# A change to a kernel

A Trainium2 kernel in raw Bass for eight cores. Each change is traced through the code before it is run; then its result is given, and at the end why.

## The inputs

From the reference program:

~~~python
kernel_name = 'mk_seq_postln_d1_jaxref_1024_66a343'
def setup_inputs(seed: int = 0):
    np.random.seed(seed)
    _w = jnp.asarray
    def _L0_attn_setup():
        import jax, jax.numpy as jnp
        import numpy as np
        B, N, D, H, BS = (4, 4096, 1024, 16, 64)
        key = jax.random.key(seed)
        ks = jax.random.split(key, 5)
        s = 0.02
        w = lambda k: jax.random.normal(k, (D, D), dtype=jnp.float32) * s
        return {'x': jax.random.normal(ks[0], (B, N, D), dtype=jnp.float32), 'Wq': w(ks[1]), 'bq': jnp.zeros((D,), jnp.float32), 'Wk': w(ks[2]), 'bk': jnp.zeros((D,), jnp.float32), 'Wv': w(ks[3]), 'bv': jnp.zeros((D,), jnp.float32), 'Wo': w(ks[4]), 'bo': jnp.zeros((D,), jnp.float32), 'global_indices': jnp.array([0, N // BS - 1], dtype=jnp.int32)}
    _L0_attn_in = _L0_attn_setup()
    def _L0_ffn_setup():
        import jax, jax.numpy as jnp
        import numpy as np
        B, S, D, H, E, K = (4, 2048, 1024, 4096, 4, 2)
        key = jax.random.key(seed)
        ks = jax.random.split(key, 7)
        s1 = 1.0 / np.sqrt(D)
        s2 = 1.0 / np.sqrt(H)
        return {'x': jax.random.normal(ks[0], (B, S, D), jnp.float32), 'w1': jax.random.uniform(ks[1], (E, D, H), jnp.float32, -s1, s1), 'b1': jax.random.uniform(ks[2], (E, H), jnp.float32, -s1, s1), 'w2': jax.random.uniform(ks[3], (E, H, D), jnp.float32, -s2, s2), 'b2': jax.random.uniform(ks[4], (E, D), jnp.float32, -s2, s2), 'wr': jax.random.uniform(ks[5], (D, E), jnp.float32, -s1, s1), 'br': jax.random.uniform(ks[6], (E,), jnp.float32, -s1, s1)}
    _L0_ffn_in = _L0_ffn_setup()
    _d = {
        "L0_attn_x": _L0_attn_in["x"],
        "L0_attn_Wq": _L0_attn_in["Wq"],
        "L0_attn_bq": _L0_attn_in["bq"],
        "L0_attn_Wk": _L0_attn_in["Wk"],
        "L0_attn_bk": _L0_attn_in["bk"],
        "L0_attn_Wv": _L0_attn_in["Wv"],
        "L0_attn_bv": _L0_attn_in["bv"],
        "L0_attn_Wo": _L0_attn_in["Wo"],
        "L0_attn_bo": _L0_attn_in["bo"],
        "L0_attn_global_indices": _L0_attn_in["global_indices"],
        "L0_ffn_w1": _L0_ffn_in["w1"],
        "L0_ffn_b1": _L0_ffn_in["b1"],
        "L0_ffn_w2": _L0_ffn_in["w2"],
        "L0_ffn_b2": _L0_ffn_in["b2"],
        "L0_ffn_wr": _L0_ffn_in["wr"],
        "L0_ffn_br": _L0_ffn_in["br"],
    }
    _x0 = _d["L0_attn_x"]
    _d["L0_attn_x"] = jax.random.normal(jax.random.fold_in(jax.random.key(seed), 1), (16, 2048, 1024), dtype=_x0.dtype)
    del _x0
    return _d
~~~

## The kernel

This version passes the check below. Parts that the changes do not touch are left out, as marked.

~~~python
from contextlib import ExitStack
import numpy as np
import concourse.bass as bass
import concourse.mybir as mybir
from concourse.bass_utils import run_bass_kernel_spmd
F32 = mybir.dt.float32
BF16 = mybir.dt.bfloat16
U32 = mybir.dt.uint32
AF = mybir.ActivationFunctionType
ALU = mybir.AluOpType
AX = mybir.AxisListType
N_CORES = 8
B_CORE = 2
SEQ = 2048
D = 1024
NH = 16
DH = 64
BS = 64
NB = SEQ // BS
E = 4
HID = 4096
TOK = B_CORE * SEQ
NPR = 8
NCH = SEQ // 128
NBLK = TOK // 128
TILE = 512
NFULL, NHALF = 14, 7
ORDER = ("F",) * NFULL + ("H",) * NHALF
NT = len(ORDER)
NQ = [4 if o == "F" else 2 for o in ORDER]
QC = [sum(NQ[:j]) for j in range(NT + 1)]
CS_HC = (1, 3, 4, 6, 7)
CAP = TOK
VT = 40
GROUPS = ((0, 8), (8, 8), (16, 8), (24, 6), (30, 2))
XLD = [(kind, NCH * b + c) for b in range(B_CORE) for kind in "wo" for c in range(NCH)]
XIDX = {key: i for i, key in enumerate(XLD)}
TRASH = 512
SEMS = (
    "const", "vi", "cst_ld", "bo_ld", "bvb_ld", "wv_ld", "wo_ld", "wqk_ld0", "wqk_ld1",
    "xt_ld0", "xt_ld1", "xt_ld2", "xt_ld3", "bq8", "init_st", "wrb_ld", "rp_ld", "won_ld", "sm3", "wo_ps", "wow", "xws", "lg_ps", "lg_rd",
    "pp_ps0", "pp_ps1", "pp_ev0", "pp_ev1", "vg_cp", "g_cp", "gq_cp",
    "s_ps", "mx", "exp", "t_ps", "pt_ev", "pv_ps", "rz", "nrm", "ctx",
    "rmx", "rrz",
    "ct_ps", "ct_ev", "o_ps", "r_add", "bst", "agg", "lnv", "rstd", "nmr", "x1",
    "xr_ld0", "xr_ld1", "xr_ld2", "bo_s", "bo3", "cvt", "acc_st0", "acc_st1", "acc_st2", "xs_st0", "xs_st1",
# ... lines 47 to 55 left out
def build_program(g_gather, g_keep):
    NK = len(g_keep)
    nc = bass.Bass("TRN2", target_bir_lowering=False)
    def hbm(name, shape, dt, kind="Internal"):
        return nc.dram_tensor(name, shape, dt, kind=kind).ap()
    IN = "ExternalInput"
# ... lines 62 to 87 left out
    S = {n: es.enter_context(nc.semaphore(n)) for n in SEMS}
    def sb(es_, name, shape, dtype):
        return es_.enter_context(nc.sbuf_tensor(name, shape, dtype))
    def psum(name, shape, dtype):
        return es.enter_context(nc.psum_tensor(name, shape, dtype))
    ident = sb(es, "ident", [128, 128], BF16)
# ... lines 94 to 123 left out
    es_a = ExitStack()
    wv = sb(es_a, "wv_sb", [128, 8 * D], BF16)
    wqk = [sb(es_a, f"wqk_sb{i}", [128, 2 * D], BF16) for i in range(2)]
    xT = sb(es_a, "xT_sb", [128, 8 * SEQ], BF16)
    kT = [sb(es_a, f"kT{i}", [128, SEQ], BF16) for i in range(2)]
    V = sb(es_a, "V", [128, NCH * NH * 65], BF16)
    qT = [sb(es_a, f"qT{i}", [128, SEQ], BF16) for i in range(2)]
    wo = sb(es_a, "wo_sb", [128, 8 * D], BF16)
    ctx = sb(es_a, "ctx", [128, NCH * D], BF16)
    kTg = [sb(es_a, f"kTg{i}", [128, 128], BF16) for i in range(2)]
    qTg = [sb(es_a, f"qTg{i}", [128, 128], BF16) for i in range(2)]
    vg = sb(es_a, "vg", [128, NH * 65], BF16)
    bv_b = sb(es_a, "bv_b", [128, D], BF16)
    bo3 = sb(es_a, "bo3", [128, D], BF16)
    bqk = sb(es_a, "bqk_sb", [128, 16], F32)
    bq8 = sb(es_a, "bq8", [128, 8], F32)
    nmx = [sb(es_a, f"nmx{i}", [128, 4], F32) for i in range(3)]
    rzt = sb(es_a, "rzt", [128, 4], F32)
    rmx4 = sb(es_a, "rmx4", [128, 4], F32)
    rnmx = sb(es_a, "rnmx", [128, 2], F32)
    rrzt = sb(es_a, "rrzt", [128, 1], F32)
    ctxT = [sb(es_a, f"ctxT{i}", [128, D], BF16) for i in range(2)]
    xr = [sb(es_a, f"xr{i}", [128, D], F32) for i in range(3)]
    xb16 = [sb(es_a, f"xb16_{i}", [128, D], BF16) for i in range(2)]
    junk = sb(es_a, "junk", [128, D], BF16)
    with ExitStack() as e1:
        P = [sb(e1, f"P{i}", [128, 640], BF16) for i in range(3)]
        PT = [sb(e1, f"PT{i}", [128, 640], BF16) for i in range(2)]
        P_row = sb(e1, "P_row", [128, SEQ], BF16)
        PT_row = sb(e1, "PT_row", [128, SEQ], BF16)
        ntmp = [sb(e1, f"ntmp{i}", [128, 256], F32) for i in range(2)]
    es_a.close()
    wr_b = wv.bitcast(F32)
    won = ctx[:, 8 * D:16 * D]
# ... lines 158 to 187 left out
    psP = [psum("psP0", [128, 512], F32), psum("psP1", [128, 512], F32)]
    psPb = [t.bitcast(BF16) for t in psP]
    psS = psum("psS", [128, 2048], F32)
    psT = psum("psT", [128, 1024], BF16)
    psV = psum("psV", [128, 512], F32)
    gateF = tab.bitcast(F32)
    ddF = dd.bitcast(F32)
    NPAIRS = NPR * B_CORE
    RANKS_AT = {}
    for g, (k0, nb) in enumerate(GROUPS):
        RANKS_AT.setdefault(min(k0 + nb, k0 - k0 % NCH + NCH - 1), []).append(g)
    def n_acc(i):
        return sum(1 for j in range(i % 3, i + 1, 3) if XLD[j][0] == "o")
    def next_rows(j, hf, q):
        n2 = NQ[j + 1] if j + 1 < NT else 0
        at = NQ[j] * hf + q
        return [q2 for q2 in range(n2) if max(0, 2 * NQ[j] - 1 - n2 + q2) == at]
    R1_STEP = {3: 0, 4: 1, 5: 2, 6: 3}
    R2_STEP = {7: 0, 8: 1, 9: 2, 10: 3}
    RT_STEP = {12: 0, 13: 1}
    RV_STEP = 15
    POS = {}
    nbank = [0, 0]
    def put(key, bank):
        POS[key] = (bank, nbank[bank])
        nbank[bank] += 1
    def kq_in_pair(n):
        return (n + 1) % NPR != 0
    def kq_part(n, c):
        m, s = (n + 1, c - 2) if c >= 2 else (n, c + 14)
        if m % NPR == 0 or m >= NPAIRS:
            return None
        return m, (s // 2) % 4, s // 8, s % 2
    def put_kq(n):
        for tt in range(4):
            put(("k", n, tt), 0)
            put(("q", n, tt), 1)
    def put_v(b):
        for c in range(NCH):
            put(("v", b, c, 0), 0)
            put(("v", b, c, 1), 1)
# ... lines 229 to 255 left out
    def kq_col(t, which, dc):
        return wqk[t % 2][:, 1024 * which + 128 * dc:1024 * which + 128 * dc + 128]
    def vcol(c, h):
        return V[:, (NH * c + h) * 65:(NH * c + h) * 65 + 65]
    glob = set(g_keep)
    def plain_parts(c):
        keep = [g for g in (2 * c, 2 * c + 1) if g not in glob]
        if len(keep) == 2:
            return 0, 128
        if len(keep) == 0:
            return None
        return (0, 64) if keep[0] % 2 == 0 else (64, 128)
# ... lines 268 to 283 left out
        def load_x(i):
            if i >= 3:
                kind, k = XLD[i - 3]
                if kind == "w":
                    sp.wait_ge(S["xws"], E * (k + 1))
                else:
                    sp.wait_ge(S[f"acc_st{i % 3}"], 32 * n_acc(i - 3))
            k = XLD[i][1]
            sp.dma_start(xr[i % 3][:, :], x_h[128 * k:128 * k + 128, :]).then_inc(S[f"xr_ld{i % 3}"], 16)
# ... lines 293 to 344 left out
    def run_gpsimd(gp):
        def load_wqk(n):
            if n >= 2:
                for w in range(2):
                    bank, m = POS[("kq"[w], n - 2, 3)]
                    gp.wait_ge(S[f"pp_ps{bank}"], m + 1)
            gp.dma_start(wqk[n % 2][:, :], wqk_h[n % NPR]).then_inc(S[f"wqk_ld{n % 2}"], 16)
        def load_xT(b):
            for t in range(4):
                gp.dma_start(xT[:, 4096 * t:4096 * t + 4096], xT_h[b][t]).then_inc(S[f"xt_ld{t}"], 16)
        load_wqk(0)
        load_xT(0)
        gp.dma_start(wv[:, :], wv_h).then_inc(S["wv_ld"], 16)
        gp.dma_start(bv_b[:, :], bv_h.partition_broadcast(128)).then_inc(S["bvb_ld"], 16)
        gp.memset(ones_bf[:, :], 1.0)
        gp.memset(ones32[:, :], 1.0)
        gp.memset(ident[:, :], 0.0)
        gp.memset(epsc[:, :], 1e-5)
        gp.memset(mcar[:, :], 0.0)
        gp.memset(mcar_bf[:, :], 0.0)
        for e in range(E):
            gp.memset(wts4[:, e:e + 1], float(E - e))
            gp.memset(ebase[:, e:e + 1], float(CAP * e))
        gp.memset(V[:, :].rearrange("p (c k) -> p c k", k=65)[:, :, 64:65], 1.0)
# ... lines 369 to 379 left out
        gp.memset(bo3[:, :], 0.0)
        gp.memset(vinit, 0).then_inc(S["vi"], 1)
        gp.wait_ge(S["vi"], 1)
        gp.iota(vinit.rearrange("p (t q w) -> p t q w", q=4, w=2)[:, :, :, 0], [[0, VT], [128, 4]],
                base=TOK, channel_multiplier=1).then_inc(S["vi"], 1)
        gp.affine_select(out=ident[:, :], in_=ident[:, :], compare_op=ALU.not_equal, fill=1.0,
                         base=0, pattern=[[-1, 128]], channel_multiplier=1)
        gp.affine_select(out=ltri[:, :], in_=ones_bf[:, :], compare_op=ALU.is_gt, fill=0.0,
                         base=0, pattern=[[1, 128]], channel_multiplier=-1).then_inc(S["const"], 1)
        jobs = [(w, s, k, e) for e in range(E) for k in range(8)
                for w, s in ((w1_h, w1s), (w2_h, w2s))]
        def cast(i):
            src, dst, k, e = jobs[i]
            gp.dma_start(dst[k][128 * e:128 * e + 128, :],
                         src[k][128 * e:128 * e + 128, :]).then_inc(S["cast0" if e == 0 else "castr"], 16)
        load_wqk(1)
        gp.dma_start(won, won_h).then_inc(S["won_ld"], 16)
        gp.dma_start(wo[:, :], wo_h).then_inc(S["wo_ld"], 16)
        for b in range(B_CORE):
            for pr in range(NPR):
# ... lines 400 to 403 left out
                if pr == NPR - 1 and b + 1 < B_CORE:
# ... lines 405 to 407 left out
                    gp.wait_ge(S["xws"], E * NCH * (b + 1))
                    gp.dma_start(wv[:, :], wv_h).then_inc(S["wv_ld"], 16)
                for i in range(4):
                    cast(4 * n + i)
# ... lines 412 to 418 left out
        def load_tab(j):
            gp.indirect_dma_start(tab[:, 2 * QC[j]:2 * QC[j + 1]], None, vt8 if NQ[j] == 4 else vt4,
                                  bass.IndirectOffsetOnAxis(ap=vidx[:, j:j + 1], axis=0)).then_inc(S["tab_ld"], 16)
        def load_rows(j):
            gp.wait_ge(S["tab_ld"], 16 * (j + 1))
            if j:
                gp.wait_ge(S["ft_ps"], QC[j])
            for q in range(NQ[j]):
                t = 2 * (QC[j] + q)
                gp.indirect_dma_start(xg[:, D * q:D * q + D], None, xs,
                                      bass.IndirectOffsetOnAxis(ap=tab[:, t:t + 1], axis=0)
                                      ).then_inc(S["xg_ld"], 16)
        def load_b1(j):
            if j:
                gp.wait_ge(S["h_act"], 32 * (j - 1) + 1)
            gp.indirect_dma_start(b1g[j % 2][:, :], None, b1_h,
                                  bass.IndirectOffsetOnAxis(ap=widx[:, j:j + 1], axis=0)).then_inc(S["b1_ld"], 16)
        def load_w(dst, srcs, sem, k, j):
            gp.indirect_dma_start(dst[:, 4096 * k:4096 * k + 4096], None, srcs[k],
                                  bass.IndirectOffsetOnAxis(ap=wnew[:, j:j + 1], axis=0),
                                  bounds_check=last_w, oob_is_err=False).then_inc(S[f"{sem}{k}"], 16)
# ... lines 440 to 489 left out
    def run_tensor(pe):
        pe.wait_ge(S["const"], 1)
        def claim(key):
            bank, m = POS[key]
            if m:
                pe.wait_ge(S[f"pp_ev{bank}"], m)
            return bank
        def kq_half(n, tt, which, half):
# ... lines 498 to 507 left out
            if half:
                mm.then_inc(S[f"pp_ps{bank}"], 1)
        def kq_tile(n, tt, which):
            kq_half(n, tt, which, 0)
            kq_half(n, tt, which, 1)
        def v_tile(b, c, half):
            bank = claim(("v", b, c, half))
            if c == 0 and half == 0:
                pe.wait_ge(S["wv_ld"], 16 * (b + 1))
            for dc in range(8):
                o = 4096 * (c // 4) + 512 * dc + 128 * (c % 4)
                mm = pe.matmul(psP[bank][:, :], xT[:, o:o + 128],
                               wv[:, D * dc + 512 * half:D * dc + 512 * half + 512], start=dc == 0, stop=dc == 7)
            mm.then_inc(S[f"pp_ps{bank}"], 1)
        def scores(n, c):
            G = 16 * n + c
            if c == 0:
                bank, m = POS[("k", n, 3)]
                pe.wait_ge(S[f"pp_ev{bank}"], m + 1)
                pe.wait_ge(S["g_cp"], n + 1)
            if c % 4 == 0:
                bank, m = POS[("q", n, c // 4)]
                pe.wait_ge(S[f"pp_ev{bank}"], m + 1)
            if c == 0:
                if n == NPR:
                    pe.wait_ge(S["r_add"], 2 * NCH)
            if G >= 2:
                pe.wait_ge(S["exp"], G - 1)
            lo, hi = (64 * (2 * c - 1)) % SEQ, (64 * (2 * c + 2)) % SEQ
            for u in range(2):
                o = 1024 * (G % 2) + 512 * u
                pe.matmul(psS[:, o + 64:o + 192], qT[n % 2][64 * u:64 * u + 64, 128 * c:128 * c + 128],
                          kT[n % 2][64 * u:64 * u + 64, 128 * c:128 * c + 128], start=True, stop=False)
            for u in range(2):
                o = 1024 * (G % 2) + 512 * u
                pe.matmul(psS[0:64, o:o + 64], qT[n % 2][64 * u:64 * u + 64, 128 * c:128 * c + 64],
                          kT[n % 2][64 * u:64 * u + 64, lo:lo + 64], start=False, stop=False)
                pe.matmul(psS[64:128, o:o + 64], qT[n % 2][64 * u:64 * u + 64, 128 * c + 64:128 * c + 128],
                          kT[n % 2][64 * u:64 * u + 64, hi:hi + 64], start=False, stop=False)
            for u in range(2):
                o = 1024 * (G % 2) + 512 * u
                mm = pe.matmul(psS[:, o + 192:o + 320], qT[n % 2][64 * u:64 * u + 64, 128 * c:128 * c + 128],
                               kTg[n % 2][64 * u:64 * u + 64, :], start=False, stop=True)
            mm.then_inc(S["s_ps"], 1)
        def turn(n, c):
            G = 16 * n + c
            pe.wait_ge(S["exp"], G + 1)
            if G:
                pe.wait_ge(S["pt_ev"], G)
            if c == 0 and n == NPR:
                pe.wait_ge(S["ct_ev"], NCH)
            for u in range(2):
                p = P[G % 3][:, 320 * u:320 * u + 320]
                o = 320 * u
                pe.matmul(psT[:, o:o + 128], p[:, 64:192], ident[:, :], start=True, stop=True, is_transpose=True)
                pe.matmul(psT[64:128, o + 128:o + 192], p[0:64, 0:64], ident[0:64, 0:64], start=True, stop=True,
                          is_transpose=True)
                pe.matmul(psT[0:64, o + 128:o + 192], p[64:128, 0:64], ident[64:128, 64:128], start=True, stop=True,
                          is_transpose=True)
                mm = pe.matmul(psT[:, o + 192:o + 320], p[:, 192:320], ident[:, :], start=True, stop=True,
                               is_transpose=True)
            mm.then_inc(S["t_ps"], 1)
        def values(n, c):
            G = 16 * n + c
            pe.wait_ge(S["pt_ev"], G + 1)
            if G:
                pe.wait_ge(S["nrm"], G)
            if c == 0:
                pe.wait_ge(S["vg_cp"], n // NPR + 1)
                if n == NPR:
                    pe.wait_ge(S["rt_i"], 2)
                    pe.wait_ge(S["lg_rd"], NCH)
            for u in range(2):
                h = 2 * (n % NPR) + u
                t = PT[G % 2][:, 320 * u:320 * u + 320]
                o = 130 * u
                cl, ch = (c - 1) % NCH, (c + 1) % NCH
                pe.matmul(psV[:, o:o + 65], t[:, 0:128], vcol(c, h), start=u == 0, stop=False)
                pe.matmul(psV[64:128, o:o + 65], t[0:64, 128:192], vcol(ch, h)[0:64, :], start=False, stop=False)
                pe.matmul(psV[0:64, o:o + 65], t[64:128, 128:192], vcol(cl, h)[64:128, :], start=False, stop=False)
                mm = pe.matmul(psV[:, o + 65:o + 130], t[:, 192:320], vg[:, 65 * h:65 * h + 65], start=False,
                               stop=u == 1)
            mm.then_inc(S["pv_ps"], 1)
        def row_scores(n, i, j, again):
            bank = claim((("r1", "r2")[again], n, i, j))
            if again == 0 and j == 0 and i == 0:
                pe.wait_ge(S["gq_cp"], n + 1)
            for u in range(2):
                mm = pe.matmul(psP[bank][64 * u:64 * u + 64, :], qTg[n % 2][64 * u:64 * u + 64, 64 * i:64 * i + 64],
                               kT[n % 2][64 * u:64 * u + 64, 512 * j:512 * j + 512], start=True, stop=True)
            mm.then_inc(S[f"pp_ps{bank}"], 1)
        def row_turn(n, i, half):
            bank = claim(("rt", n, i, half))
            for j in (2 * half, 2 * half + 1):
                bank2, m2 = POS[("r2", n, i, j)]
                pe.wait_ge(S[f"pp_ev{bank2}"], m2 + 1)
            for j in range(8):
                ci = 8 * half + j
                mm = pe.matmul(psPb[bank][:, 128 * j:128 * j + 128], P_row[:, 128 * ci:128 * ci + 128],
                               ident[:, :], start=True, stop=True, is_transpose=True)
            mm.then_inc(S[f"pp_ps{bank}"], 1)
        def row_values(n, i):
            bank = claim(("rv", n, i))
            for half in range(2):
                bank2, m2 = POS[("rt", n, i, half)]
                pe.wait_ge(S[f"pp_ev{bank2}"], m2 + 1)
            for u in range(2):
                for ci in range(16):
                    mm = pe.matmul(psP[bank][64 * u:64 * u + 64, 0:65],
                                   PT_row[:, 128 * ci + 64 * u:128 * ci + 64 * u + 64],
                                   vcol(ci, 2 * (n % NPR) + u), start=ci == 0, stop=ci == 15)
            mm.then_inc(S[f"pp_ps{bank}"], 1)
        def ctx_turn(k):
            b, c = k // NCH, k % NCH
            if c == 0:
                pe.wait_ge(S["ctx"], 128 * (b + 1))
                pe.wait_ge(S["pt_ev"], 128 * (b + 1))
                if NK:
                    bank, m = POS[("rv", NPR * b + NPR - 1, NK - 1)]
# ... lines 627 to 629 left out
            for f in range(8):
                mm = pe.matmul(psT[:, 128 * f:128 * f + 128], ctx[:, D * c + 128 * f:D * c + 128 * f + 128],
                               ident[:, :], start=True, stop=True, is_transpose=True)
            mm.then_inc(S["ct_ps"], 1)
        def out_proj(k):
            c = k % NCH
# ... lines 636 to 676 left out
        for tt in range(4):
# ... lines 678 to 742 left out
        def rows_turn(j, q):
            pe.wait_ge(S["xg_ld"], 16 * QC[j + 1])
            if QC[j] + q:
                pe.wait_ge(S["ft_ev"], QC[j] + q)
            else:
                pe.wait_ge(S["ct_ev"], NBLK)
            for dc in range(8):
                mm = pe.matmul(psT[:, 128 * dc:128 * dc + 128], xg[:, D * q + 128 * dc:D * q + 128 * dc + 128],
                               ident[:, :], start=True, stop=True, is_transpose=True)
            mm.then_inc(S["ft_ps"], 1)
        for q in range(NQ[0]):
            rows_turn(0, q)
        for j in range(NT):
# ... lines 756 to 759 left out
            for hc in range(32):
# ... lines 761 to 765 left out
                for dc in range(8):
                    o = 4096 * (hc // 4) + 512 * dc + 128 * (hc % 4)
                    mm = pe.matmul(psS[:, 512 * (m % 4):512 * (m % 4) + w], w1sb[:, o:o + 128],
                                   xTf[:, TILE * dc:TILE * dc + w], start=dc == 0, stop=dc == 7)
                mm.then_inc(S["h_ps"], 1)
            for hf in range(2):
                for q in range(NQ[j]):
# ... lines 773 to 775 left out
                    for hc in range(32):
# ... lines 777 to 780 left out
                        mm = pe.matmul(psP[s % 2][:, :], hT[:, TILE * hc + 128 * q:TILE * hc + 128 * q + 128],
                                       w2sb[:, 16384 * hf + 512 * hc:16384 * hf + 512 * hc + 512],
                                       start=hc == 0, stop=hc == 31)
                    mm.then_inc(S["y_ps"], 1)
                    for q2 in next_rows(j, hf, q):
                        rows_turn(j + 1, q2)
# ... lines 787 to 789 left out
        for half in range(2):
            pe.matmul(psS[:, 512 * half:512 * half + 512], ones32[:, :], cacc[:, 512 * half:512 * half + 512],
                      start=True, stop=False)
            pe.matmul(psS[:, 512 * half:512 * half + 512], ones32[0:E, :], b2sb[0:E, 512 * half:512 * half + 512],
                      start=False, stop=True).then_inc(S["cs_ps"], 1)
    def run_scalar(ac):
        def q_evac(n, tt):
            bank, m = POS[("q", n, tt)]
            ac.wait_ge(S[f"pp_ps{bank}"], m + 1)
            if n == 0 and tt == 0:
                ac.wait_ge(S["bq8"], 1)
            ac.activation(qT[n % 2][:, 512 * tt:512 * tt + 512], psP[bank][:, :], AF.Identity,
                          bias=bq8[:, n % NPR:n % NPR + 1], scale=0.125).then_inc(S[f"pp_ev{bank}"], 1)
        def soft(n, c):
            G = 16 * n + c
            ac.wait_ge(S["mx"], G + 1)
            if G >= 3:
                ac.wait_ge(S["t_ps"], G - 2)
            for u in range(2):
                o = 1024 * (G % 2) + 512 * u
                ac.activation(P[G % 3][:, 320 * u:320 * u + 192], psS[:, o:o + 192], AF.Exp,
                              bias=nmx[G % 3][:, u:u + 1])
                a = ac.activation(P[G % 3][:, 320 * u + 192:320 * u + 320], psS[:, o + 192:o + 320], AF.Exp,
                                  bias=nmx[G % 3][:, 2 + u:3 + u])
            a.then_inc(S["exp"], 1)
        def turned(n, c):
            G = 16 * n + c
            ac.wait_ge(S["t_ps"], G + 1)
            if G >= 2:
                ac.wait_ge(S["pv_ps"], G - 1)
            ac.activation(PT[G % 2][:, :], psT[:, 0:640], AF.Copy).then_inc(S["pt_ev"], 1)
        def row_soft(n, i, j):
            R = NK * n + i
            if j == 0:
                ac.wait_ge(S["rmx"], R + 1)
                if R:
                    before = (n, i - 1) if i else (n - 1, NK - 1)
                    for half in range(2):
                        bank, m = POS[("rt", *before, half)]
                        ac.wait_ge(S[f"pp_ps{bank}"], m + 1)
            bank, m = POS[("r2", n, i, j)]
            ac.wait_ge(S[f"pp_ps{bank}"], m + 1)
            ac.activation(P_row[:, 512 * j:512 * j + 512], psP[bank][:, :], AF.Exp,
                          bias=rnmx[:, R % 2:R % 2 + 1]).then_inc(S[f"pp_ev{bank}"], 1)
        ac.wait_ge(S["cst_ld"], 32)
        for tt in range(4):
            q_evac(0, tt)
        for b in range(B_CORE):
# ... lines 838 to 856 left out
            def ctx_turned(k):
                ac.wait_ge(S["ct_ps"], k + 1)
                if k >= 2:
                    ac.wait_ge(S["o_ps"], 2 * (k - 1))
                ac.activation(ctxT[k % 2][:, :], psT[:, :], AF.Copy).then_inc(S["ct_ev"], 1)
            ctx_turned(NCH * b)
            for c in range(NCH):
# ... lines 864 to 881 left out
                for g in RANKS_AT.get(k, ()):
                    ac.wait_ge(S["rt_d"], g + 1)
                    ac.activation(rts[5][:, 0:GROUPS[g][1]], rts[4][:, 0:GROUPS[g][1]], AF.Exp).then_inc(S["rt_e"], 1)
        ac.wait_ge(S["b1a_ld"], 16)
        ac.activation(gb1a[:, :], b1a[:, :], AF.Gelu).then_inc(S["gb1a"], 1)
        for j in range(NT):
# ... lines 888 to 892 left out
            for hc in range(32):
# ... lines 894 to 897 left out
                ac.activation(hT[:, TILE * hc:TILE * hc + w], psS[:, 512 * (m % 4):512 * (m % 4) + w], AF.Gelu,
                              bias=b1g[j % 2][:, hc:hc + 1]).then_inc(S["h_act"], 1)
        for half in range(2):
            ac.wait_ge(S["cs_ps"], half + 1)
            ac.activation(csum[:, 512 * half:512 * half + 512], psS[:, 512 * half:512 * half + 512],
                          AF.Copy).then_inc(S["cs_ev"], 1)
        for k in range(NBLK):
            i = k % 2
            ac.wait_ge(S["t_agg"], k + 1)
            ac.activation(mv[i][:, 2:3], mv[i][:, 1:2], AF.Ln, bias=epsc[:, :]).then_inc(S["t_ln"], 1)
            ac.wait_ge(S["t_ln"], k + 1)
            ac.activation(mv[i][:, 2:3], mv[i][:, 2:3], AF.Exp, scale=-0.5).then_inc(S["t_rs"], 1)
            ac.wait_ge(S["t_nm"], k + 1)
            ac.activation(tb[k][:, :], tb[k][:, :], AF.Identity, bias=mv[i][:, 3:4],
                          scale=mv[i][:, 2:3]).then_inc(S["t_y"], 1)
    def run_vector(v):
        n_rt = 0
        def k_evac(n, tt):
            bank, m = POS[("k", n, tt)]
            v.wait_ge(S[f"pp_ps{bank}"], m + 1)
            v.tensor_scalar(kT[n % 2][:, 512 * tt:512 * tt + 512], psP[bank][:, :],
                            bqk[:, 8 + n % NPR:9 + n % NPR], None, ALU.add).then_inc(S[f"pp_ev{bank}"], 1)
        def gq_copies(n):
            bank, m = POS[("q", n, 3)]
            v.wait_ge(S[f"pp_ev{bank}"], m + 1)
            for i, g in enumerate(g_keep):
                cp = v.tensor_copy(qTg[n % 2][:, 64 * i:64 * i + 64], qT[n % 2][:, 64 * g:64 * g + 64])
            cp.then_inc(S["gq_cp"], 1)
        def g_copies(n):
            bank, m = POS[("k", n, 3)]
            v.wait_ge(S[f"pp_ev{bank}"], m + 1)
            for i, g in enumerate(g_gather):
                cp = v.tensor_copy(kTg[n % 2][:, 64 * i:64 * i + 64], kT[n % 2][:, 64 * g:64 * g + 64])
            cp.then_inc(S["g_cp"], 1)
        def v_evac(b, c):
            for half in range(2):
                bank, m = POS[("v", b, c, half)]
                v.wait_ge(S[f"pp_ps{bank}"], m + 1)
                v.tensor_tensor(
                    V[:, 65 * (NH * c + 8 * half):65 * (NH * c + 8 * half + 8)].rearrange(
                        "p (h k) -> p h k", k=65)[:, :, 0:64],
                    psP[bank][:, :].rearrange("p (h k) -> p h k", k=64),
                    bv_b[:, 512 * half:512 * half + 512].rearrange("p (h k) -> p h k", k=64),
                    ALU.add).then_inc(S[f"pp_ev{bank}"], 1)
        def vg_copies(b):
            for half in range(2):
                bank, m = POS[("v", b, NCH - 1, half)]
                v.wait_ge(S[f"pp_ev{bank}"], m + 1)
            for i, g in enumerate(g_gather):
                cp = v.tensor_copy(vg[64 * i:64 * i + 64, :],
                                   V[64 * (g % 2):64 * (g % 2) + 64, 65 * NH * (g // 2):65 * NH * (g // 2 + 1)])
            cp.then_inc(S["vg_cp"], 1)
        def maxes(n, c):
            G = 16 * n + c
            v.wait_ge(S["s_ps"], G + 1)
            if G >= 3:
                v.wait_ge(S["exp"], G - 2)
            s3 = psS[:, 1024 * (G % 2):1024 * (G % 2) + 1024].rearrange("p (u k) -> p u k", k=512)
            v.reduce_max(nmx[G % 3][:, 0:2], s3[:, :, 0:192], AX.X, negate=True)
            v.reduce_max(nmx[G % 3][:, 2:4], s3[:, :, 192:320], AX.X, negate=True).then_inc(S["mx"], 1)
        def normal(n, c):
            G = 16 * n + c
            v.wait_ge(S["pv_ps"], G + 1)
            o4 = psV[:, 0:260].rearrange("p (k w) -> p k w", w=65)
            if G:
                v.wait_ge(S["nrm"], G)
            v.reciprocal(rzt[:, :].unsqueeze(2), o4[:, :, 64:65]).then_inc(S["rz"], 1)
            v.wait_ge(S["rz"], G + 1)
            if G >= 2:
                v.wait_ge(S["ctx"], G - 1)
            v.tensor_tensor(ntmp[G % 2][:, :].rearrange("p (k w) -> p k w", w=64), o4[:, :, 0:64],
                            rzt[:, :].unsqueeze(2).broadcast_to([128, 4, 64]), ALU.mult).then_inc(S["nrm"], 1)
            v.wait_ge(S["nrm"], G + 1)
            parts = plain_parts(c)
            pr = n % NPR
            if c == 0 and n == NPR:
                v.wait_ge(S["ct_ps"], NCH)
            if parts is None:
                v.memset(dum[:, :], 0.0).then_inc(S["ctx"], 1)
            else:
                lo, hi = parts
                t4 = ntmp[G % 2][lo:hi, :].rearrange("p (u s w) -> p u s w", s=2, w=64)
                v.tensor_tensor(ctx[lo:hi, D * c + 128 * pr:D * c + 128 * pr + 128].rearrange(
                    "p (u w) -> p u w", w=64), t4[:, :, 0, :], t4[:, :, 1, :], ALU.add).then_inc(S["ctx"], 1)
        def row_max(n, i, j):
            R = NK * n + i
            bank, m = POS[("r1", n, i, j)]
            v.wait_ge(S[f"pp_ps{bank}"], m + 1)
            v.reduce_max(rmx4[:, j:j + 1], psP[bank][:, :], AX.X).then_inc(S[f"pp_ev{bank}"], 1)
            if j == 3:
                v.wait_ge(S[f"pp_ev{bank}"], m + 1)
                if R >= 2:
                    before = divmod(R - 2, NK)
                    for j2 in (2, 3):
                        bank2, m2 = POS[("r2", *before, j2)]
                        v.wait_ge(S[f"pp_ev{bank2}"], m2 + 1)
                v.reduce_max(rnmx[:, R % 2:R % 2 + 1], rmx4[:, :], AX.X, negate=True).then_inc(S["rmx"], 1)
        def row_turned(n, i, half):
            R = NK * n + i
            bank, m = POS[("rt", n, i, half)]
            v.wait_ge(S[f"pp_ps{bank}"], m + 1)
            if R:
                before = (n, i - 1) if i else (n - 1, NK - 1)
                bank2, m2 = POS[("rv", *before)]
                v.wait_ge(S[f"pp_ps{bank2}"], m2 + 1)
            v.tensor_copy(PT_row[:, 1024 * half:1024 * half + 1024], psPb[bank][:, :]).then_inc(S[f"pp_ev{bank}"], 1)
        def row_normal(n, i):
            R, g = NK * n + i, g_keep[i]
            bank, m = POS[("rv", n, i)]
            v.wait_ge(S[f"pp_ps{bank}"], m + 1)
            v.reciprocal(rrzt[:, :], psP[bank][:, 64:65]).then_inc(S["rrz"], 1)
            v.wait_ge(S["rrz"], R + 1)
            for u in range(2):
                o = D * (g // 2) + 128 * (n % NPR) + 64 * u
                cp = v.tensor_scalar(ctx[64 * (g % 2):64 * (g % 2) + 64, o:o + 64],
                                     psP[bank][64 * u:64 * u + 64, 0:64], rrzt[64 * u:64 * u + 64, :], None, ALU.mult)
            cp.then_inc(S[f"pp_ev{bank}"], 1)
        def x_router(b, m):
            k, e = NCH * b + m // E, m % E
            i = XIDX["w", k]
            v.wait_ge(S[f"xr_ld{i % 3}"], 16 * (i // 3 + 1))
            if m == 0:
                v.wait_ge(S["wrb_ld"], 16 * (b + 1))
            if k == 0 and e == 0:
                v.wait_ge(S["init_st"], 64)
            else:
                v.wait_ge(S["xws"], E * k + e)
            v.scalar_tensor_tensor(junk[:, :], xr[i % 3][:, :], 1.0, wr_b[:, D * e:D * e + D], ALU.mult,
                                   ALU.mult, accum_out=xw[:, E * k + e:E * k + e + 1]).then_inc(S["xws"], 1)
        def in_three(parts, x, rest):
            for i in range(3):
                step(v.tensor_copy(parts[i], rest if i else x))
                if i < 2:
                    step(v.tensor_tensor(rest, rest if i else x, parts[i], ALU.subtract))
        def router_small():
            v.wait_ge(S["rp_ld"], 32)
            step(v.tensor_copy(sm[:, 0:32], wrp))
            w3 = wrp.rearrange("p (c e) -> p e c", e=E)
            step(v.reduce_sum(sm[:, 32:36], w3, AX.X))
            b3 = smr[:, 0:32].rearrange("p (e c) -> p e c", c=8)
            step(v.tensor_tensor(b3, w3, bop.unsqueeze(1).broadcast_to([128, E, 8]), ALU.mult))
            step(v.reduce_sum(sm[:, 36:40], b3, AX.X))
            in_three([sm3[:, 40 * i:40 * i + 40] for i in range(3)], sm, smr)
            v.memset(dum[:, :], 0.0).then_inc(S["sm3"], 1)
        def router_out():
            v.wait_ge(S["wo_ps"], 1)
            step(v.reduce_sum(wof.rearrange("p (c e) -> p c e", e=E),
                              psV[:, 320:416].rearrange("p (c s e) -> p c e s", s=3, e=E), AX.X))
            step(v.reduce_sum(wb[:, :], psV[:, 416:440].rearrange("p (s k) -> p k s", s=3), AX.X))
            w4 = wow[:, :].rearrange("p (c s e) -> p s c e", s=3, e=E)
            in_three([w4[:, i] for i in range(3)], wof.rearrange("p (c e) -> p c e", e=E),
                     wor.rearrange("p (c e) -> p c e", e=E))
            v.memset(dum[:, :], 0.0).then_inc(S["wow"], 1)
        def step(op):
            nonlocal n_rt
            op.then_inc(S["rt"], 1)
            n_rt += 1
            v.wait_ge(S["rt"], n_rt)
# ... lines 1056 to 1063 left out
            def be(t):
                return t[:, 0:E * nb].rearrange("p (b e) -> p b e", e=E)
            def wide(t):
                return t[:, 0:nb].unsqueeze(2).broadcast_to([128, nb, E])
            def each(t):
                return t[:, 0:E].unsqueeze(1).broadcast_to([128, nb, E])
# ... lines 1070 to 1094 left out
            def be(t):
                return t[:, 0:E * nb].rearrange("p (b e) -> p b e", e=E)
# ... lines 1097 to 1120 left out
        v.tensor_scalar(bq8[:, :], bqk[:, 0:8], 0.125, None, ALU.mult).then_inc(S["bq8"], 1)
        for tt in range(4):
# ... lines 1123 to 1235 left out
        EJ, WI = rtt[1][:, 0:NT], rtt[2][:, 0:NT]
# ... lines 1237 to 1242 left out
        WN = rtt[3][:, 0:NT]
# ... lines 1244 to 1253 left out
        def rows_turned(j, q):
            v.wait_ge(S["ft_ps"], QC[j] + q + 1)
            if q == 0 and j:
                v.wait_ge(S["h_ps"], 32 * j)
            v.tensor_copy(xTf[:, :].rearrange("p (c t) -> p c t", t=TILE)[:, :, 128 * q:128 * q + 128],
                          psT[:, :].rearrange("p (c t) -> p c t", t=128)).then_inc(S["ft_ev"], 1)
# ... lines 1260 to 1304 left out
        def shift(k):
            i = k % 2
            v.wait_ge(S["t_rs"], k + 1)
            v.wait_ge(S["t_agg"], k + 1)
            v.scalar_tensor_tensor(mv[i][:, 3:4], mv[i][:, 0:1], -1.0, mv[i][:, 2:3], ALU.mult,
                                   ALU.mult).then_inc(S["t_nm"], 1)
# ... lines 1311 to 1334 left out
def _gi_semantics(gi, nb):
    gi = [int(v) for v in np.asarray(gi).tolist()]
    wrapped = [v + nb if v < 0 else v for v in gi]
    g_gather = [min(max(v, 0), nb - 1) for v in wrapped]
    g_keep = sorted({v for v in wrapped if 0 <= v < nb})
    return g_gather, g_keep
def kernel(L0_attn_x, L0_attn_Wq, L0_attn_bq, L0_attn_Wk, L0_attn_bk,
# ... lines 1342 to 1345 left out
    B = x.shape[0]
    g_gather, g_keep = _gi_semantics(L0_attn_global_indices, NB)
    nc = build_program(g_gather, g_keep)
    def f32(a):
        return np.ascontiguousarray(a, dtype=np.float32)
    def by_part(w):
        w = f32(w).T.reshape(8, 128, D)
        return f32(w.transpose(1, 0, 2))
# ... lines 1354 to 1371 left out
        "w2": f32(w2.reshape(8, E * 128, 4096)),
        "b2": f32(L0_ffn_b2),
    }
    in_maps = []
    for c in range(N_CORES):
        shard = x[B_CORE * c:B_CORE * (c + 1)]
        xT = f32(shard.transpose(0, 2, 1).reshape(B_CORE, 8, 128, 4, 512).transpose(0, 3, 2, 1, 4)
                 .reshape(B_CORE, 4, 128, 4096))
        in_maps.append(dict(common, x=f32(shard.reshape(TOK, D)), xT=xT))
    res = run_bass_kernel_spmd(nc, in_maps, core_ids=list(range(N_CORES)))
    out = np.concatenate([np.asarray(r["y"]).reshape(B_CORE, SEQ, D)
                          for r in res.results], axis=0)
    return out.astype(np.float32)
~~~

## The check

Each version is built for the chip and then run in the instruction-level simulator with its race detector on. The run must end, and the outputs must be finite and agree with the reference within bounds. A version can fail by a data race, a semaphore race, a deadlock, NaN or inf, wrong values, a read of memory that it has not written, or a refusal by the build. The simulator fills memory that was never written with NaN and refuses most reads of bytes that still belong to an earlier tile. The race detector takes semaphore waits and drains, with what follows from them, as order. Queue order serves between TensorE's matmuls and transposes, except in the row-tile case below; on another engine it does not order a compute instruction's write after an earlier compute instruction's read, whatever the distance. It also counts as data races, when nothing orders them, two engines on one PSUM bank and 32-partition quadrant, reads included; two matmuls from different row tiles of one tiling mode into one bank and quadrant; and two Pool instructions in which different Q7 cores both read or both write the same 16 partitions, the cores being counted from each operand's start partition. A wait on an engine's compute instruction covers its earlier compute instructions. Most reads of SBUF or PSUM bytes last written under another tensor's name are refused, padding included.

## Change 1, to the kernel above

~~~diff
--- before.py
+++ after.py
@@ -37,7 +37,7 @@
 XIDX = {key: i for i, key in enumerate(XLD)}
 TRASH = 512
 SEMS = (
-    "const", "vi", "cst_ld", "bo_ld", "bvb_ld", "wv_ld", "wo_ld", "wqk_ld0", "wqk_ld1",
+    "const", "vi", "mqk", "cst_ld", "bo_ld", "bvb_ld", "wv_ld", "wo_ld", "wqk_ld0", "wqk_ld1",
     "xt_ld0", "xt_ld1", "xt_ld2", "xt_ld3", "bq8", "init_st", "wrb_ld", "rp_ld", "won_ld", "sm3", "wo_ps", "wow", "xws", "lg_ps", "lg_rd",
     "pp_ps0", "pp_ps1", "pp_ev0", "pp_ev1", "vg_cp", "g_cp", "gq_cp",
     "s_ps", "mx", "exp", "t_ps", "pt_ev", "pv_ps", "rz", "nrm", "ctx",
@@ -137,6 +137,8 @@
     bo3 = sb(es_a, "bo3", [128, D], BF16)
     bqk = sb(es_a, "bqk_sb", [128, 16], F32)
     bq8 = sb(es_a, "bq8", [128, 8], F32)
+    mq = sb(es_a, "mq", [2, 128], BF16)
+    mk = sb(es_a, "mk", [2, 256], BF16)
     nmx = [sb(es_a, f"nmx{i}", [128, 4], F32) for i in range(3)]
     rzt = sb(es_a, "rzt", [128, 4], F32)
     rmx4 = sb(es_a, "rmx4", [128, 4], F32)
@@ -147,8 +149,8 @@
     xb16 = [sb(es_a, f"xb16_{i}", [128, D], BF16) for i in range(2)]
     junk = sb(es_a, "junk", [128, D], BF16)
     with ExitStack() as e1:
-        P = [sb(e1, f"P{i}", [128, 640], BF16) for i in range(3)]
-        PT = [sb(e1, f"PT{i}", [128, 640], BF16) for i in range(2)]
+        P = [sb(e1, f"P{i}", [128, 768], BF16) for i in range(3)]
+        PT = [sb(e1, f"PT{i}", [128, 768], BF16) for i in range(2)]
         P_row = sb(e1, "P_row", [128, SEQ], BF16)
         PT_row = sb(e1, "PT_row", [128, SEQ], BF16)
         ntmp = [sb(e1, f"ntmp{i}", [128, 256], F32) for i in range(2)]
@@ -359,6 +361,8 @@
         gp.memset(ones_bf[:, :], 1.0)
         gp.memset(ones32[:, :], 1.0)
         gp.memset(ident[:, :], 0.0)
+        gp.memset(mq[:, :], 1.0)
+        gp.memset(mk[:, :], -1e30)
         gp.memset(epsc[:, :], 1e-5)
         gp.memset(mcar[:, :], 0.0)
         gp.memset(mcar_bf[:, :], 0.0)
@@ -384,6 +388,15 @@
                 base=TOK, channel_multiplier=1).then_inc(S["vi"], 1)
         gp.affine_select(out=ident[:, :], in_=ident[:, :], compare_op=ALU.not_equal, fill=1.0,
                          base=0, pattern=[[-1, 128]], channel_multiplier=1)
+        gp.affine_select(out=mq[:, :], in_=mq[:, :], compare_op=ALU.is_gt, fill=0.0,
+                         base=1, pattern=[[1, 128]], channel_multiplier=-64).then_inc(S["mqk"], 1)
+        gp.affine_select(out=mk[:, :], in_=mk[:, :], compare_op=ALU.is_gt, fill=0.0,
+                         base=-191, pattern=[[1, 256]], channel_multiplier=192).then_inc(S["mqk"], 1)
+        gp.wait_ge(S["mqk"], 2)
+        gp.affine_select(out=mq[:, :], in_=mq[:, :], compare_op=ALU.is_gt, fill=0.0,
+                         base=64, pattern=[[-1, 128]], channel_multiplier=64)
+        gp.affine_select(out=mk[:, :], in_=mk[:, :], compare_op=ALU.is_gt, fill=0.0,
+                         base=256, pattern=[[-1, 256]], channel_multiplier=-192)
         gp.affine_select(out=ltri[:, :], in_=ones_bf[:, :], compare_op=ALU.is_gt, fill=0.0,
                          base=0, pattern=[[1, 128]], channel_multiplier=-1).then_inc(S["const"], 1)
         jobs = [(w, s, k, e) for e in range(E) for k in range(8)
@@ -525,29 +538,28 @@
                 bank, m = POS[("k", n, 3)]
                 pe.wait_ge(S[f"pp_ev{bank}"], m + 1)
                 pe.wait_ge(S["g_cp"], n + 1)
-            if c % 4 == 0:
-                bank, m = POS[("q", n, c // 4)]
+            if c == 0 or c in (3, 7, 11):
+                bank, m = POS[("q", n, (c + 1) // 4)]
                 pe.wait_ge(S[f"pp_ev{bank}"], m + 1)
             if c == 0:
                 if n == NPR:
                     pe.wait_ge(S["r_add"], 2 * NCH)
             if G >= 2:
                 pe.wait_ge(S["exp"], G - 1)
-            lo, hi = (64 * (2 * c - 1)) % SEQ, (64 * (2 * c + 2)) % SEQ
+            lo = 128 * c
+            parts = ((0, lo, 256),) if c < NCH - 1 else ((0, lo, 128), (128, 0, 128))
+            for i, (at, k0, w) in enumerate(parts):
+                for u in range(2):
+                    o = 1024 * (G % 2) + 512 * u + at
+                    pe.matmul(psS[:, o:o + w], qT[n % 2][64 * u:64 * u + 64, 128 * c:128 * c + 128],
+                              kT[n % 2][64 * u:64 * u + 64, k0:k0 + w], start=i == 0, stop=False)
             for u in range(2):
                 o = 1024 * (G % 2) + 512 * u
-                pe.matmul(psS[:, o + 64:o + 192], qT[n % 2][64 * u:64 * u + 64, 128 * c:128 * c + 128],
-                          kT[n % 2][64 * u:64 * u + 64, 128 * c:128 * c + 128], start=True, stop=False)
+                pe.matmul(psS[:, o + 256:o + 384], qT[n % 2][64 * u:64 * u + 64, 128 * c:128 * c + 128],
+                          kTg[n % 2][64 * u:64 * u + 64, :], start=False, stop=False)
             for u in range(2):
                 o = 1024 * (G % 2) + 512 * u
-                pe.matmul(psS[0:64, o:o + 64], qT[n % 2][64 * u:64 * u + 64, 128 * c:128 * c + 64],
-                          kT[n % 2][64 * u:64 * u + 64, lo:lo + 64], start=False, stop=False)
-                pe.matmul(psS[64:128, o:o + 64], qT[n % 2][64 * u:64 * u + 64, 128 * c + 64:128 * c + 128],
-                          kT[n % 2][64 * u:64 * u + 64, hi:hi + 64], start=False, stop=False)
-            for u in range(2):
-                o = 1024 * (G % 2) + 512 * u
-                mm = pe.matmul(psS[:, o + 192:o + 320], qT[n % 2][64 * u:64 * u + 64, 128 * c:128 * c + 128],
-                               kTg[n % 2][64 * u:64 * u + 64, :], start=False, stop=True)
+                mm = pe.matmul(psS[:, o:o + 256], mq[:, :], mk[:, :], start=False, stop=True)
             mm.then_inc(S["s_ps"], 1)
         def turn(n, c):
             G = 16 * n + c
@@ -557,15 +569,10 @@
             if c == 0 and n == NPR:
                 pe.wait_ge(S["ct_ev"], NCH)
             for u in range(2):
-                p = P[G % 3][:, 320 * u:320 * u + 320]
-                o = 320 * u
-                pe.matmul(psT[:, o:o + 128], p[:, 64:192], ident[:, :], start=True, stop=True, is_transpose=True)
-                pe.matmul(psT[64:128, o + 128:o + 192], p[0:64, 0:64], ident[0:64, 0:64], start=True, stop=True,
-                          is_transpose=True)
-                pe.matmul(psT[0:64, o + 128:o + 192], p[64:128, 0:64], ident[64:128, 64:128], start=True, stop=True,
-                          is_transpose=True)
-                mm = pe.matmul(psT[:, o + 192:o + 320], p[:, 192:320], ident[:, :], start=True, stop=True,
-                               is_transpose=True)
+                for i in range(3):
+                    o = 384 * u + 128 * i
+                    mm = pe.matmul(psT[:, o:o + 128], P[G % 3][:, o:o + 128], ident[:, :], start=True, stop=True,
+                                   is_transpose=True)
             mm.then_inc(S["t_ps"], 1)
         def values(n, c):
             G = 16 * n + c
@@ -579,13 +586,11 @@
                     pe.wait_ge(S["lg_rd"], NCH)
             for u in range(2):
                 h = 2 * (n % NPR) + u
-                t = PT[G % 2][:, 320 * u:320 * u + 320]
+                t = PT[G % 2][:, 384 * u:384 * u + 384]
                 o = 130 * u
-                cl, ch = (c - 1) % NCH, (c + 1) % NCH
                 pe.matmul(psV[:, o:o + 65], t[:, 0:128], vcol(c, h), start=u == 0, stop=False)
-                pe.matmul(psV[64:128, o:o + 65], t[0:64, 128:192], vcol(ch, h)[0:64, :], start=False, stop=False)
-                pe.matmul(psV[0:64, o:o + 65], t[64:128, 128:192], vcol(cl, h)[64:128, :], start=False, stop=False)
-                mm = pe.matmul(psV[:, o + 65:o + 130], t[:, 192:320], vg[:, 65 * h:65 * h + 65], start=False,
+                pe.matmul(psV[:, o:o + 65], t[:, 128:256], vcol((c + 1) % NCH, h), start=False, stop=False)
+                mm = pe.matmul(psV[:, o + 65:o + 130], t[:, 256:384], vg[:, 65 * h:65 * h + 65], start=False,
                                stop=u == 1)
             mm.then_inc(S["pv_ps"], 1)
         def row_scores(n, i, j, again):
@@ -798,7 +803,11 @@
             ac.wait_ge(S[f"pp_ps{bank}"], m + 1)
             if n == 0 and tt == 0:
                 ac.wait_ge(S["bq8"], 1)
-            ac.activation(qT[n % 2][:, 512 * tt:512 * tt + 512], psP[bank][:, :], AF.Identity,
+            cut = 0 if tt else 64
+            if tt == 0:
+                ac.activation(qT[n % 2][:, SEQ - 64:SEQ], psP[bank][:, 0:64], AF.Identity,
+                              bias=bq8[:, n % NPR:n % NPR + 1], scale=0.125)
+            ac.activation(qT[n % 2][:, 512 * tt + cut - 64:512 * tt + 448], psP[bank][:, cut:512], AF.Identity,
                           bias=bq8[:, n % NPR:n % NPR + 1], scale=0.125).then_inc(S[f"pp_ev{bank}"], 1)
         def soft(n, c):
             G = 16 * n + c
@@ -807,9 +816,9 @@
                 ac.wait_ge(S["t_ps"], G - 2)
             for u in range(2):
                 o = 1024 * (G % 2) + 512 * u
-                ac.activation(P[G % 3][:, 320 * u:320 * u + 192], psS[:, o:o + 192], AF.Exp,
+                ac.activation(P[G % 3][:, 384 * u:384 * u + 256], psS[:, o:o + 256], AF.Exp,
                               bias=nmx[G % 3][:, u:u + 1])
-                a = ac.activation(P[G % 3][:, 320 * u + 192:320 * u + 320], psS[:, o + 192:o + 320], AF.Exp,
+                a = ac.activation(P[G % 3][:, 384 * u + 256:384 * u + 384], psS[:, o + 256:o + 384], AF.Exp,
                                   bias=nmx[G % 3][:, 2 + u:3 + u])
             a.then_inc(S["exp"], 1)
         def turned(n, c):
@@ -817,7 +826,7 @@
             ac.wait_ge(S["t_ps"], G + 1)
             if G >= 2:
                 ac.wait_ge(S["pv_ps"], G - 1)
-            ac.activation(PT[G % 2][:, :], psT[:, 0:640], AF.Copy).then_inc(S["pt_ev"], 1)
+            ac.activation(PT[G % 2][:, :], psT[:, 0:768], AF.Copy).then_inc(S["pt_ev"], 1)
         def row_soft(n, i, j):
             R = NK * n + i
             if j == 0:
@@ -927,7 +936,8 @@
             bank, m = POS[("k", n, 3)]
             v.wait_ge(S[f"pp_ev{bank}"], m + 1)
             for i, g in enumerate(g_gather):
-                cp = v.tensor_copy(kTg[n % 2][:, 64 * i:64 * i + 64], kT[n % 2][:, 64 * g:64 * g + 64])
+                r = (g + 1) % NB
+                cp = v.tensor_copy(kTg[n % 2][:, 64 * i:64 * i + 64], kT[n % 2][:, 64 * r:64 * r + 64])
             cp.then_inc(S["g_cp"], 1)
         def v_evac(b, c):
             for half in range(2):
@@ -944,8 +954,9 @@
                 bank, m = POS[("v", b, NCH - 1, half)]
                 v.wait_ge(S[f"pp_ev{bank}"], m + 1)
             for i, g in enumerate(g_gather):
+                r = (g + 1) % NB
                 cp = v.tensor_copy(vg[64 * i:64 * i + 64, :],
-                                   V[64 * (g % 2):64 * (g % 2) + 64, 65 * NH * (g // 2):65 * NH * (g // 2 + 1)])
+                                   V[64 * (r % 2):64 * (r % 2) + 64, 65 * NH * (r // 2):65 * NH * (r // 2 + 1)])
             cp.then_inc(S["vg_cp"], 1)
         def maxes(n, c):
             G = 16 * n + c
@@ -953,8 +964,8 @@
             if G >= 3:
                 v.wait_ge(S["exp"], G - 2)
             s3 = psS[:, 1024 * (G % 2):1024 * (G % 2) + 1024].rearrange("p (u k) -> p u k", k=512)
-            v.reduce_max(nmx[G % 3][:, 0:2], s3[:, :, 0:192], AX.X, negate=True)
-            v.reduce_max(nmx[G % 3][:, 2:4], s3[:, :, 192:320], AX.X, negate=True).then_inc(S["mx"], 1)
+            v.reduce_max(nmx[G % 3][:, 0:2], s3[:, :, 0:256], AX.X, negate=True)
+            v.reduce_max(nmx[G % 3][:, 2:4], s3[:, :, 256:384], AX.X, negate=True).then_inc(S["mx"], 1)
         def normal(n, c):
             G = 16 * n + c
             v.wait_ge(S["pv_ps"], G + 1)
@@ -1375,7 +1386,7 @@
     in_maps = []
     for c in range(N_CORES):
         shard = x[B_CORE * c:B_CORE * (c + 1)]
-        xT = f32(shard.transpose(0, 2, 1).reshape(B_CORE, 8, 128, 4, 512).transpose(0, 3, 2, 1, 4)
+        xT = f32(np.roll(shard, 64, axis=1).transpose(0, 2, 1).reshape(B_CORE, 8, 128, 4, 512).transpose(0, 3, 2, 1, 4)
                  .reshape(B_CORE, 4, 128, 4096))
         in_maps.append(dict(common, x=f32(shard.reshape(TOK, D)), xT=xT))
     res = run_bass_kernel_spmd(nc, in_maps, core_ids=list(range(N_CORES)))
~~~

### Trace

1. Hunks, in order.
- `SEMS`: adds `mqk`.
- Allocation: `mq` [2,128] and `mk` [2,256] in bf16; `P` and `PT` grow from 640 to 768 columns.
- Pool: two memsets, four `affine_select`s, and `wait_ge(S["mqk"], 2)`.
- `scores`: the q wait moves to c = 0, 3, 7, 11. A 256-wide window goes to `psS` o..o+256, the global keys to o+256..o+384, and a K=2 mask matmul follows.
- `turn`, `values`: three full transposes per head into `psT`; three full-height matmuls into `psV`.
- `q_evac`: columns written 64 lower, with a wrap. `soft`, `turned`, `maxes`: new widths.
- `g_copies`, `vg_copies`: r = (g+1) % 32. Host: `np.roll(shard, 64, axis=1)`.

2. Space and layout. `P` adds 3×256 B, `PT` 2×256 B, `mq` 256 B and `mk` 512 B: 2048 B per partition. The outer tensors and the later-phase layout are left out, so neither the total nor the new aliasing with later buffers can be formed. This remains a residual risk.

3. Pool constants. Do the in-place selects read finished bytes? `gp.memset(vinit, 0).then_inc(S["vi"], 1)` comes after both memsets, and `gp.wait_ge(S["vi"], 1)` covers them. The first selects increment `mqk` to 1 and 2; the wait for 2 precedes the second selects. The Trainium skill's GPSIMD page warns about different Q7 cores, but every operand here starts at partition 0 with two rows, all on core 0. The final `const` increment covers the second selects, and the PE begins with `pe.wait_ge(S["const"], 1)`. Ordered.

4. Mask values. The passing `ident` and `ltri` fix the convention: keep where base + multiplier·p + step·i passes the comparison.
- `mq`: 1+i−64p>0, then 64−i+64p>0. Row 0 is 1 for i<64; row 1 is 1 for i≥64.
- `mk`: i−191+192p>0, then 256−i−192p>0. Row 0 is −1e30 on 192..255; row 1 on 0..63.

Queries 0..63 therefore lose window columns 192..255, and queries 64..127 lose 0..63. The value is finite in bf16, and the other products are zero.

5. Rolled coordinates. Rolled position p holds token p−64. Chunk c's queries are tokens 128c..128c+127, and their union window is tokens 128c−64..128c+191, which is rolled 128c..128c+255.
- c=0: rolled 0..255; the first 64 are tokens 1984..2047, as the old `lo` gave.
- c=7: rolled 896..1151.
- c=15: (0,1920,128) and (128,0,128); the second holds tokens 1984..2047 and 0..63.

The mask removes exactly the fourth block for each half.

6. `q_evac`. Tile 0 sends columns 0..63 to 1984..2047 and 64..511 to 0..447. Tile 1 goes to 448..959, tile 2 to 960..1471, tile 3 to 1472..1983. All 2048 columns are written once. Chunk 3 needs tokens 384..511, hence tile 1: `(c + 1) // 4` = 1. Chunks 7 and 11 need tiles 2 and 3; chunk 15 needs tiles 3 and 0, both already awaited.

Could the earlier wait deadlock? `kq_part` issues q tile 1 with s=10,11 at (n−1, 12..13), tile 2 at (n−1, 14..15) and tile 3 at (n, 0..1). All lie well before chunks 3, 7 and 11. No cycle follows from these lines.

7. Overwriting `qT` 1984..2047. Tile 0 of pair n+1 now writes it, where tile 3 did. The tile's matmuls sit at (n, 10..11), after scores (n−1, 15); the `pp_ps` wait covers those reads. For g=31, `gq_copies(n-1)` also reads those columns on VectorE, but `row_scores` waits on `gq_cp` before this projection. For pair n itself, `gq_copies` waits on tile 3, later than tile 0. The uncounted first activation is covered by the second's `pp_ev` increment on the same engine. Closed.

8. PSUM accumulation. Each head has its own 2 KiB bank. The first part has `start=True` and clears the bank's bits; at c=15 the part at +128 finds clear bits and overwrites. Global scores overwrite 256..383, and the mask adds onto 0..255, as the Trainium skill's PSUM page describes. Columns 384..511 are never read.

9. Row tiles. Does the mask conflict? Scores for u=1 use rows 64..127, while `mq[:, :]` starts at row 0 and writes the same bank. Head u=0 overlaps in rows; u=1 does not. K=2 fits a 32-row tile, whereas the scores use 64-row tiles, so these are different tiling modes. The check's conflict, and the Trainium skill's measured collision, concern different row tiles of one tiling mode. Between the two heads' masks the row tile is the same, and between the two heads' scores the banks differ. The stated condition is not met, but how queue order is treated across modes with disjoint rows is not spelled out. This is the riskiest place.

10. Softmax and transpose. `maxes` takes 0..255 and 256..383; each query has unmasked scores, so the maximum is ordinary and masked exponentials become 0. `P` is filled at 384u+0..383. Transposes write `psT` 0..767 of 1024, one bank, all with K=128. `turned` copies exactly those 768. The waits on `t_ps`, `pv_ps` and `exp` keep their distances: G=0 and 1 need no recycling wait on `PT`, and G=2 waits `pv_ps` 1.

11. Values. `t[:, 0:128]` meets V chunk c and `t[:, 128:256]` chunk (c+1)%16; at c=15 that is chunk 0, matching step 5. Full-height outputs remove the old row-tile matmuls. `vg_cp` follows the evacuation of V chunk 15, so every chunk is written. The first matmul for u=0 clears the bank's bits; the others use fresh columns or accumulate.

12. Global copies. g=0 gives r=1 and g=31 gives r=0, the rolled blocks holding tokens 0..63 and 1984..2047. `vg_copies` now goes from partitions 64..127 to 0..63 and back: one SBUF input, so the two-input quadrant hazard does not arise, and `row_normal` already moves 64-row halves this way.

13. Row path and residual. `row_scores` and `row_values` use keys and V in the same rolled order, so the sum over keys is unchanged; `qTg` comes from unrolled `qT`. `ctx` and `x_h` stay in token order. Parts of `run_scalar` and `ctx_turn` are left out, and no verdict rests on them.

14. Weighing. Algebra, waits and widths close. The riskiest access is the u=1 mask matmul into a bank written by row tile 64; the differing tiling mode closes it under the check's wording. A data race there is the main alternative, followed by the unseen layout. The forecast is a pass.

Verdict before the run: it passes the check (chance of passing: 75 in 100).

### Result

The version passed the check. It also gave the right result on a Trainium2 chip.

## Why change 1 passed

A near version failed with a data race:

~~~text
RaceCondition: Single-core race (core 0)
READ(mq) without proper synchronization with prior op WRITE(mq) which is Pool instruction #55, but this READ is only synchronized with Pool instructions through #52.
Prior Instruction I-612 :  PL TensorScalarAffineSelect out=[dt.bfloat16@mq_set:[[128, 2], [1, 128]]] in=[R[Pool_zero], dt.bfloat16@mq_set:[[128, 2], [1, 128]]] base=1 pattern=[[1, 128]] channel_multiplier=-64 compare_op=AluOpType.is_gt fill_value=nan 
[cut]
~~~

From that version to this one:

~~~diff
--- before.py
+++ after.py
@@ -38,5 +38,5 @@
 TRASH = 512
 SEMS = (
-    "const", "vi", "cst_ld", "bo_ld", "bvb_ld", "wv_ld", "wo_ld", "wqk_ld0", "wqk_ld1",
+    "const", "vi", "mqk", "cst_ld", "bo_ld", "bvb_ld", "wv_ld", "wo_ld", "wqk_ld0", "wqk_ld1",
     "xt_ld0", "xt_ld1", "xt_ld2", "xt_ld3", "bq8", "init_st", "wrb_ld", "rp_ld", "won_ld", "sm3", "wo_ps", "wow", "xws", "lg_ps", "lg_rd",
     "pp_ps0", "pp_ps1", "pp_ev0", "pp_ev1", "vg_cp", "g_cp", "gq_cp",
@@ -390,9 +390,10 @@
                          base=0, pattern=[[-1, 128]], channel_multiplier=1)
         gp.affine_select(out=mq[:, :], in_=mq[:, :], compare_op=ALU.is_gt, fill=0.0,
-                         base=1, pattern=[[1, 128]], channel_multiplier=-64)
+                         base=1, pattern=[[1, 128]], channel_multiplier=-64).then_inc(S["mqk"], 1)
+        gp.affine_select(out=mk[:, :], in_=mk[:, :], compare_op=ALU.is_gt, fill=0.0,
+                         base=-191, pattern=[[1, 256]], channel_multiplier=192).then_inc(S["mqk"], 1)
+        gp.wait_ge(S["mqk"], 2)
         gp.affine_select(out=mq[:, :], in_=mq[:, :], compare_op=ALU.is_gt, fill=0.0,
                          base=64, pattern=[[-1, 128]], channel_multiplier=64)
-        gp.affine_select(out=mk[:, :], in_=mk[:, :], compare_op=ALU.is_gt, fill=0.0,
-                         base=-191, pattern=[[1, 256]], channel_multiplier=192)
         gp.affine_select(out=mk[:, :], in_=mk[:, :], compare_op=ALU.is_gt, fill=0.0,
                          base=256, pattern=[[-1, 256]], channel_multiplier=-192)
~~~

The most fragile new access is the in-place build of `mq` and `mk`: two `affine_select`s each on Pool, the second reading what the first wrote. The line that keeps it right is `gp.wait_ge(S["mqk"], 2)`. The first `mq` select raises `mqk` by one, the first `mk` select by another, and both second selects follow the wait.

The near version had neither the semaphore nor the wait. Its message names `READ(mq)` against a write by Pool #55, the select with `base=1` and `channel_multiplier=-64`, ordered only through #52. The reader's id is cut, but it can only be the second `mq` select: the PE's reads come after `pe.wait_ge(S["const"], 1)`, whose increment on a later Pool instruction covers #55, and no other line reads `mq` after that write. The `mk` pair stood unordered there too; the message does not name it.

The rule comes from the check and the message: Pool program order did not count as order for this read after a write. The GPSIMD page's measured stale read concerns different Q7 cores, while both selects here start at partition 0 with two rows. Whether the near version would harm a chip was not run.

The memsets are covered by the `vi` wait. The values hold as well: `mq` and `mk` put -1e30 on window columns 192..255 for queries 0..63, and on 0..63 for queries 64..127.

The trace in hindsight. The forecast was right. Step 3 met the point on which the near version failed: it traced the two `mqk` increments, the wait for 2, and the later `const` increment.

Step 5 is false in "exactly the fourth block for each half": queries 64..127 lose the first window block, columns 0..63, as step 4 had it. The other numbers recount, including 2048 B in step 2 and the wait tiles 1, 2, 3 at chunks 3, 7, 11.

Step 7 is false in "For g=31, `gq_copies(n-1)` also reads those columns": the inputs give the indices 0 and 63, so with 32 blocks `_gi_semantics` returns `g_gather` = [0, 31] but `g_keep` = [0], and `gq_copies`, which loops over `g_keep`, reads only columns 0..63. Its place for `row_scores` also rested on left-out call sites. The pass settles step 2's space and layout doubt for the build. It also settles step 9's doubt for the checker: masks from row 0 after scores from row 64 in one bank were accepted. The chip run separately gave the right result.

To carry over. When a mask is built by successive in-place Pool selects, check that a semaphore wait or an explicit drain stands between each select and the one that reads its output, and that the last one is covered before the TensorE reads it.
